# Reordered steps in the dense pipelines of L2, CV1, CV2 and CV3 on the vector, scalar and GpSimd engines

A Trainium2 kernel in raw Bass, reviewed for correctness before it was run.

## The reference

~~~python
import numpy as np
import jax
import jax.numpy as jnp
def _softmax(x, axis=-1):
    return jax.nn.softmax(x, axis=axis)
def _gelu(x):
    return jax.nn.gelu(x, approximate=True)
def _silu(x):
    return jax.nn.silu(x)
def _sigmoid(x):
    return jax.nn.sigmoid(x)
def _layernorm(x, axis=-1, eps=1e-05):
    m = jnp.mean(x, axis=axis, keepdims=True)
    v = jnp.var(x, axis=axis, keepdims=True)
    return (x - m) / jnp.sqrt(v + eps)
def _scatter_add(tgt, idx, src, axis=0):
    return tgt.at[idx].add(src)
def _segment_sum(src, seg, n):
    return jax.ops.segment_sum(src, seg, n)
kernel_name = 'mk_gnn_resnorm_d4_gnn_r64_220398'
def setup_inputs(seed: int=0):
    np.random.seed(seed)
    _w = jnp.asarray
    def _rec_inputs():
        import jax
        import jax.numpy as jnp
        _gk = jax.random.key(seed)
        x = -0.0003713 + 1 * jax.random.normal(jax.random.fold_in(_gk, 1), (50000, 128), jnp.float32)
        _s = jax.random.randint(jax.random.fold_in(_gk, 2), (6250,), 0, 50000, jnp.int32)
        _d = jax.random.randint(jax.random.fold_in(_gk, 3), (6250,), 0, 50000, jnp.int32)
        _loop = jnp.arange(50000, dtype=jnp.int32)
        src = jnp.concatenate([_s, _d, _loop])
        dst = jnp.concatenate([_d, _s, _loop])
        _o = jnp.argsort(dst, stable=True)
        src = src[_o]
        dst = dst[_o]
        return (x, src, dst)
    x, src, dst = _rec_inputs()
    def _L0_gnn_setup():
        import jax, jax.numpy as jnp
        import numpy as np
        N = 100000
        E = 12500
        D = 128
        OUT = 128
        key = jax.random.key(seed)
        k = jax.random.split(key, 6)
        x = jax.random.normal(k[0], (N, D), dtype=jnp.float32)
        edge_index = jax.random.randint(k[1], (2, E), 0, N, dtype=jnp.int64)
        Wl = jax.random.normal(k[2], (D, OUT), dtype=jnp.float32) / np.sqrt(D)
        bl = jax.random.normal(k[3], (OUT,), dtype=jnp.float32) * 0.01
        Wr = jax.random.normal(k[4], (D, OUT), dtype=jnp.float32) / np.sqrt(D)
        br = jax.random.normal(k[5], (OUT,), dtype=jnp.float32) * 0.01
        return {'x': x, 'edge_index': edge_index, 'Wl': Wl, 'bl': bl, 'Wr': Wr, 'br': br}
    _L0_gnn_all = _L0_gnn_setup()
    _L0_gnn_in = {k: v for k, v in _L0_gnn_all.items() if k in ('Wl', 'bl', 'Wr', 'br')}
    del _L0_gnn_all
    def _L1_gnn_setup():
        import jax, jax.numpy as jnp
        import numpy as np
        N_NODES = 50000
        N_EDGES = 9375
        DIM_H = 128
        LN_EPS = 1e-05
        def _layer_norm(x, gamma, beta):
            mu = jnp.mean(x, axis=-1, keepdims=True)
            var = jnp.mean(jnp.square(x - mu), axis=-1, keepdims=True)
            return gamma * (x - mu) * jax.lax.rsqrt(var + LN_EPS) + beta
        key = jax.random.key(seed)
        ks = jax.random.split(key, 8)
        s = 1.0 / np.sqrt(DIM_H)
        return {'nodes': jax.random.normal(ks[0], (N_NODES, DIM_H), jnp.float32), 'W_msg': jax.random.normal(ks[1], (DIM_H, DIM_H), jnp.float32) * s, 'b_msg': jnp.zeros((DIM_H,), jnp.float32), 'w_ih': jax.random.normal(ks[2], (3 * DIM_H, DIM_H), jnp.float32) * s, 'w_hh': jax.random.normal(ks[3], (3 * DIM_H, DIM_H), jnp.float32) * s, 'b_ih': jnp.zeros((3 * DIM_H,), jnp.float32), 'b_hh': jnp.zeros((3 * DIM_H,), jnp.float32), 'ln_gamma': jnp.ones((DIM_H,), jnp.float32), 'ln_beta': jnp.zeros((DIM_H,), jnp.float32), 'edge_src': jax.random.randint(ks[4], (N_EDGES,), 0, N_NODES, jnp.int32), 'edge_dst': jax.random.randint(ks[5], (N_EDGES,), 0, N_NODES, jnp.int32)}
    _L1_gnn_all = _L1_gnn_setup()
    _L1_gnn_in = {k: v for k, v in _L1_gnn_all.items() if k in ('W_msg', 'b_msg', 'w_ih', 'w_hh', 'b_ih', 'b_hh', 'ln_gamma', 'ln_beta')}
    del _L1_gnn_all
    def _L2_gnn_setup():
        import jax, jax.numpy as jnp
        import numpy as np
        N = 50000
        E = 12500
        IN_DIM = 128
        OUT_DIM = 128
        key = jax.random.key(seed)
        k1, k2, k3, k4, k5, k6 = jax.random.split(key, 6)
        x = jax.random.normal(k1, (N, IN_DIM), dtype=jnp.float32)
        edge_index = jax.random.randint(k2, (2, E), 0, N, dtype=jnp.int64)
        bound = 1.0 / np.sqrt(IN_DIM)
        w_self = jax.random.uniform(k3, (OUT_DIM, IN_DIM), minval=-bound, maxval=bound, dtype=jnp.float32)
        b_self = jax.random.uniform(k4, (OUT_DIM,), minval=-bound, maxval=bound, dtype=jnp.float32)
        w_neigh = jax.random.uniform(k5, (OUT_DIM, IN_DIM), minval=-bound, maxval=bound, dtype=jnp.float32)
        b_neigh = jax.random.uniform(k6, (OUT_DIM,), minval=-bound, maxval=bound, dtype=jnp.float32)
        return {'x': x, 'edge_index': edge_index, 'w_self': w_self, 'b_self': b_self, 'w_neigh': w_neigh, 'b_neigh': b_neigh}
    _L2_gnn_all = _L2_gnn_setup()
    _L2_gnn_in = {k: v for k, v in _L2_gnn_all.items() if k in ('w_self', 'b_self', 'w_neigh', 'b_neigh')}
    del _L2_gnn_all
    def _L3_gnn_setup():
        import jax, jax.numpy as jnp
        import numpy as np
        N = 10000
        E = 10000
        D = 128
        EPS = 1e-08
        def _gcn_conv(x, src, dst, deg_isqrt, W, b, n):
            h = x @ W
            norm = deg_isqrt[src] * deg_isqrt[dst]
            msgs = h[src] * norm[:, None]
            out = jax.ops.segment_sum(msgs, dst, num_segments=n)
            return out + b
        def _pairnorm_pn(x):
            norm = jnp.sqrt(jnp.sum(x * x, axis=1, keepdims=True)) + EPS
            return x / norm
        key = jax.random.key(seed)
        ks = jax.random.split(key, 8)
        x = jax.random.normal(ks[0], (N, D), dtype=jnp.float32)
        edge_index = jax.random.randint(ks[1], (2, E), 0, N, dtype=jnp.int64)
        scale = 1.0 / np.sqrt(D)
        W1 = jax.random.normal(ks[2], (D, D), dtype=jnp.float32) * scale
        b1 = jnp.zeros((D,), dtype=jnp.float32)
        W2 = jax.random.normal(ks[3], (D, D), dtype=jnp.float32) * scale
        b2 = jnp.zeros((D,), dtype=jnp.float32)
        W3 = jax.random.normal(ks[4], (D, D), dtype=jnp.float32) * scale
        b3 = jnp.zeros((D,), dtype=jnp.float32)
        return {'x': x, 'edge_index': edge_index, 'W1': W1, 'b1': b1, 'W2': W2, 'b2': b2, 'W3': W3, 'b3': b3}
    _L3_gnn_all = _L3_gnn_setup()
    _L3_gnn_in = {k: v for k, v in _L3_gnn_all.items() if k in ('W1', 'b1', 'W2', 'b2', 'W3', 'b3')}
    del _L3_gnn_all
    return {'x': x, 'src': src, 'dst': dst, 'L0_gnn_Wl': _L0_gnn_in['Wl'], 'L0_gnn_bl': _L0_gnn_in['bl'], 'L0_gnn_Wr': _L0_gnn_in['Wr'], 'L0_gnn_br': _L0_gnn_in['br'], 'L1_gnn_W_msg': _L1_gnn_in['W_msg'], 'L1_gnn_b_msg': _L1_gnn_in['b_msg'], 'L1_gnn_w_ih': _L1_gnn_in['w_ih'], 'L1_gnn_w_hh': _L1_gnn_in['w_hh'], 'L1_gnn_b_ih': _L1_gnn_in['b_ih'], 'L1_gnn_b_hh': _L1_gnn_in['b_hh'], 'L1_gnn_ln_gamma': _L1_gnn_in['ln_gamma'], 'L1_gnn_ln_beta': _L1_gnn_in['ln_beta'], 'L2_gnn_w_self': _L2_gnn_in['w_self'], 'L2_gnn_b_self': _L2_gnn_in['b_self'], 'L2_gnn_w_neigh': _L2_gnn_in['w_neigh'], 'L2_gnn_b_neigh': _L2_gnn_in['b_neigh'], 'L3_gnn_W1': _L3_gnn_in['W1'], 'L3_gnn_b1': _L3_gnn_in['b1'], 'L3_gnn_W2': _L3_gnn_in['W2'], 'L3_gnn_b2': _L3_gnn_in['b2'], 'L3_gnn_W3': _L3_gnn_in['W3'], 'L3_gnn_b3': _L3_gnn_in['b3']}
def reference(x, src, dst, L0_gnn_Wl, L0_gnn_bl, L0_gnn_Wr, L0_gnn_br, L1_gnn_W_msg, L1_gnn_b_msg, L1_gnn_w_ih, L1_gnn_w_hh, L1_gnn_b_ih, L1_gnn_b_hh, L1_gnn_ln_gamma, L1_gnn_ln_beta, L2_gnn_w_self, L2_gnn_b_self, L2_gnn_w_neigh, L2_gnn_b_neigh, L3_gnn_W1, L3_gnn_b1, L3_gnn_W2, L3_gnn_b2, L3_gnn_W3, L3_gnn_b3):
    import jax
    import jax.numpy as jnp
    def _L0_gnn_ref(x, edge_index, Wl, bl, Wr, br):
        import jax, jax.numpy as jnp
        import numpy as np
        N = 100000
        E = 12500
        D = 128
        OUT = 128
        n = x.shape[0]
        tgt = edge_index[0]
        nbr = edge_index[1]
        agg_sum = jax.ops.segment_sum(x[nbr], tgt, num_segments=n)
        deg = jax.ops.segment_sum(jnp.ones((edge_index.shape[1],), x.dtype), tgt, num_segments=n)
        agg = agg_sum / jnp.maximum(deg, 1.0)[:, None]
        out = jax.nn.relu(x @ Wl + bl + agg @ Wr + br)
        norm = jnp.linalg.norm(out, axis=1, keepdims=True) + 1e-06
        return out / norm
    def _L1_gnn_ref(nodes, W_msg, b_msg, w_ih, w_hh, b_ih, b_hh, ln_gamma, ln_beta, edge_src, edge_dst):
        import jax, jax.numpy as jnp
        import numpy as np
        N_NODES = 50000
        N_EDGES = 9375
        DIM_H = 128
        LN_EPS = 1e-05
        def _layer_norm(x, gamma, beta):
            mu = jnp.mean(x, axis=-1, keepdims=True)
            var = jnp.mean(jnp.square(x - mu), axis=-1, keepdims=True)
            return gamma * (x - mu) * jax.lax.rsqrt(var + LN_EPS) + beta
        n_nodes = nodes.shape[0]
        msg_e = nodes[edge_src] @ W_msg.T + b_msg
        messages = jax.ops.segment_sum(msg_e, edge_dst, num_segments=n_nodes)
        msg = messages + jnp.mean(nodes, axis=0)
        gi = msg @ w_ih.T + b_ih
        gh = nodes @ w_hh.T + b_hh
        i_r, i_z, i_n = jnp.split(gi, 3, axis=-1)
        h_r, h_z, h_n = jnp.split(gh, 3, axis=-1)
        r = jax.nn.sigmoid(i_r + h_r)
        z = jax.nn.sigmoid(i_z + h_z)
        n = jnp.tanh(i_n + r * h_n)
        h_next = (1.0 - z) * n + z * nodes
        out = _layer_norm(h_next, ln_gamma, ln_beta)
        out = out + messages
        return out
    def _L2_gnn_ref(x, edge_index, w_self, b_self, w_neigh, b_neigh):
        import jax, jax.numpy as jnp
        import numpy as np
        N = 50000
        E = 12500
        IN_DIM = 128
        OUT_DIM = 128
        src = edge_index[0]
        dst = edge_index[1]
        n = x.shape[0]
        agg = jax.ops.segment_sum(x[src], dst, num_segments=n)
        deg = jax.ops.segment_sum(jnp.ones((src.shape[0],), dtype=x.dtype), dst, num_segments=n)
        deg = jnp.maximum(deg, 1.0)[:, None]
        mean_neigh = agg / deg
        return x @ w_self.T + b_self + mean_neigh @ w_neigh.T + b_neigh
    def _L3_gnn_ref(x, edge_index, W1, b1, W2, b2, W3, b3):
        import jax, jax.numpy as jnp
        import numpy as np
        N = 10000
        E = 10000
        D = 128
        EPS = 1e-08
        def _gcn_conv(x, src, dst, deg_isqrt, W, b, n):
            h = x @ W
            norm = deg_isqrt[src] * deg_isqrt[dst]
            msgs = h[src] * norm[:, None]
            out = jax.ops.segment_sum(msgs, dst, num_segments=n)
            return out + b
        def _pairnorm_pn(x):
            norm = jnp.sqrt(jnp.sum(x * x, axis=1, keepdims=True)) + EPS
            return x / norm
        n = x.shape[0]
        loops = jnp.arange(n, dtype=edge_index.dtype)
        src = jnp.concatenate([edge_index[0], loops])
        dst = jnp.concatenate([edge_index[1], loops])
        deg = jax.ops.segment_sum(jnp.ones_like(dst, dtype=x.dtype), dst, num_segments=n)
        deg_isqrt = jnp.where(deg > 0, jax.lax.rsqrt(jnp.maximum(deg, 1.0)), 0.0)
        prev = x
        for W, b in ((W1, b1), (W2, b2)):
            x = _gcn_conv(x, src, dst, deg_isqrt, W, b, n)
            x = _pairnorm_pn(x)
            x = x + prev
            prev = x
            x = jax.nn.gelu(x, approximate=False)
        return _gcn_conv(x, src, dst, deg_isqrt, W3, b3, n)
    edge_index = jnp.stack([src, dst])
    x = _layernorm(x + _L0_gnn_ref(x, edge_index, L0_gnn_Wl, L0_gnn_bl, L0_gnn_Wr, L0_gnn_br), axis=-1)
    x = _layernorm(x + _L1_gnn_ref(x, L1_gnn_W_msg, L1_gnn_b_msg, L1_gnn_w_ih, L1_gnn_w_hh, L1_gnn_b_ih, L1_gnn_b_hh, L1_gnn_ln_gamma, L1_gnn_ln_beta, src, dst), axis=-1)
    x = _layernorm(x + _L2_gnn_ref(x, edge_index, L2_gnn_w_self, L2_gnn_b_self, L2_gnn_w_neigh, L2_gnn_b_neigh), axis=-1)
    x = _layernorm(x + _L3_gnn_ref(x, edge_index, L3_gnn_W1, L3_gnn_b1, L3_gnn_W2, L3_gnn_b2, L3_gnn_W3, L3_gnn_b3), axis=-1)
    return x
_drawn_inputs = setup_inputs
def setup_inputs(seed=0):
    import zlib
    import numpy as np
    out = dict(_drawn_inputs(seed))
    spreads = {'L1_gnn_b_msg': (0.0, 0.1),
     'L1_gnn_b_ih': (0.0, 0.27),
     'L1_gnn_b_hh': (0.0, 0.402),
     'L1_gnn_ln_gamma': (1.0, 0.2),
     'L1_gnn_ln_beta': (0.0, 0.1),
     'L3_gnn_b1': (0.0, 2.0),
     'L3_gnn_b2': (0.0, 0.8),
     'L3_gnn_b3': (0.0, 0.1)}
    factors = {'L0_gnn_bl': 64.0, 'L0_gnn_br': 64.0}
    for name, (base, spread) in spreads.items():
        noise = np.random.default_rng([zlib.crc32(name.encode()), seed]).standard_normal(out[name].shape)
        drawn = base * np.exp(spread * noise) if base else spread * noise
        out[name] = jnp.asarray(drawn.astype(out[name].dtype))
    for name, factor in factors.items():
        out[name] = (out[name] * factor).astype(out[name].dtype)
    return out
~~~

## The kernel before

This version passed the check below.

Parts that the change does not touch are left out, as marked.

~~~python
from contextlib import ExitStack
import concourse.bass as bass
from concourse import mybir
ALU = mybir.AluOpType
ACT = mybir.ActivationFunctionType
AX = mybir.AxisListType
F32 = mybir.dt.float32
F16 = mybir.dt.float16
BF16 = mybir.dt.bfloat16
I32 = mybir.dt.int32
P = 128
D = 128
N = 50000
E = 62500
A = 4
BLK = P * A
NB = -(-N // BLK)
LAST = N - BLK
SHIFT = ((NB - 1) * BLK - LAST) // A
COLS = NB * A
R = 6
S = 3
EP = 125
EJ = E // EP
C = 4
G2 = 2 * C
PR = 8
MAXR = -(-EJ // (2 * PR))
KP = MAXR * 2 * PR
MAXT = -(-E // (P * G2))
KC = MAXT * G2
TRASH = N
ZROWS = 6
ROWS = 396 * P
BIG = float(1 << 24)
FILL = -2.0 * BIG
HOT = 5
HJ = 25
L0, L1, L2, CV1, CV2, CV3 = range(6)
PHASES = 6
LN_EPS = 1e-5
NORM_EPS = {L0: 1e-6, CV1: 1e-8, CV2: 1e-8}
STAGES = {
# ... lines 44 to 88 left out
STORES = {L0: 2, L1: 2, L2: 2, CV1: 3, CV2: 2, CV3: 1}
NORMED = (L0, L1, L2, CV3)
FINAL = {L0: 6, L1: 9, L2: 5, CV1: 5, CV2: 5, CV3: 5}
DEPTH = 3
def stores_before(ph, slot):
    return 16 * sum(STORES[q] for q in range(ph)) * len(range(slot, NB, R))
def build(nc, x, src, dst, Wl, bl, Wr, br, W_msg, b_msg, w_ih, w_hh, b_ih, b_hh, gamma, beta,
          w_self, b_self, w_neigh, b_neigh, W1, b1, W2, b2, W3, b3, out):
    with ExitStack() as ctx:
        def sb(name, shape, dt=F32):
            return ctx.enter_context(nc.sbuf_tensor(name, shape, dt))
        def sem(name):
            return ctx.enter_context(nc.semaphore(name))
        def table(name, rows):
            return nc.dram_tensor(name, [rows, D], F32, kind="Internal").ap()
        x1, x2, y3, h1, y4, y5 = (table(n, N) for n in ("x1", "x2", "y3", "h1", "y4", "y5"))
        sums = [table("sum_even", ROWS), table("sum_odd", ROWS)]
        lists = nc.dram_tensor("lists", [P * KC + P * KP, 2], I32, kind="Internal").ap()
        OWN = [x, x1, x2, y3, h1, y3]
        SOURCE = [x, x1, x2, y3, y4, y5]
        RESULT = [x1, x2, y3, y4, y5, out]
# ... lines 110 to 125 left out
        BIAS = {L0: bl_, L2: bself_, CV1: bc1_, CV2: bc2_, CV3: bc3_}
# ... lines 127 to 135 left out
        SCALE = {L0: inv_s, L2: inv_d, CV1: dis, CV2: dis, CV3: dis}
        SEED = {L0: own_n, L1: own_n, L2: own_n1, CV1: own_n1, CV2: own_n1}
# ... lines 138 to 143 left out
        ROOMS = 3 * R + 13 * S
# ... lines 145 to 215 left out
        bank = [ctx.enter_context(nc.psum_tensor(f"bank{i}", [P, BLK], F32)) for i in range(8)]
# ... lines 217 to 281 left out
        def _(sp):
# ... lines 283 to 321 left out
            def store_h1(k):
                after(sp, "residual", CV1, k)
                alone(sp)
                sp.dma_start(rows_of(h1, k), res[:, k.s3, :]).then_inc(stored[k.slot], 16)
            def store_result(ph, k):
                if k.last():
# ... lines 328 to 331 left out
                alone(sp)
                sp.dma_start(rows_of(RESULT[ph], k), result[:, k.s3, :]).then_inc(stored[k.slot], 16)
            def store_seed(ph, k):
                after(sp, "seeded", ph, k)
# ... lines 336 to 357 left out
        def _(pool):
# ... lines 359 to 391 left out
            def deal(q, g, first=False):
                if not first:
                    pool.wait_ge(s_dealt[g], q * (16 * PR))
                    alone(pool)
                at_ = bass.ds(q * (2 * PR) + g * PR, PR)
                pool.tensor_copy(deal_now[:, g, :], deal_i[:, at_])
                pool.tensor_copy(pairs_now[:, g, :, :], pairs[:, at_, :]).then_inc(s_deal_staged, 1)
                pool.wait_ge(s_deal_staged, q * 2 + (g + 1))
                alone(pool)
                for j in range(PR):
                    pool.indirect_dma_start(lists, bass.IndirectOffsetOnAxis(ap=deal_now[:, g, j:j + 1], axis=0),
                                            pairs_now[:, g, j, :], None).then_inc(s_dealt[g], 16)
            deal(0, 0, first=True)
# ... lines 405 to 412 left out
            def gather(ph, q, g):
                pool.wait_ge(staged[ph], q * 2 + (g + 1))
                alone(pool)
                if not (isinstance(q, int) and q == 0):
                    pool.wait_ge(summed_eq[ph], q * 2 + (g - 1))
                    alone(pool)
                for c in range(C):
                    pool.indirect_dma_start(rows_in[:, g, c, :], None, SOURCE[ph],
                                            bass.IndirectOffsetOnAxis(ap=idx_now[:, g, c:c + 1], axis=0)
                                            ).then_inc(landed[ph][g], 16)
            def add(ph, q, g, first=False):
# ... lines 424 to 431 left out
                for c in range(C):
                    pool.indirect_dma_start(sums[ph % 2], bass.IndirectOffsetOnAxis(ap=to_now[:, room, c:c + 1], axis=0),
                                            rows_sum[:, room, c, :], None, compute_op=ALU.add).then_inc(added[ph], 16)
            def aggregate(ph):
                if ph == L0:
                    pool.wait_ge(s_zeroed, 32)
                else:
                    for slot in range(R):
                        pool.wait_ge(stored[slot], stores_before(ph, slot))
# ... lines 441 to 451 left out
                pool.memset(pass_mark[:, :], 0.0).then_inc(s_pass_done, 1)
            def power(ph, k, out_, in_, i, needs, gives):
                after(pool, needs, ph, k)
                pool.tensor_tensor(out_[:, k.slot, :], in_[:, k.slot, :], powers[:, i, :], ALU.pow).then_inc(stage[gives], 1)
            def prescale(k):
                after(pool, "own_added", L0, k)
                after(pool, "turned", L0, k.back(S))
                pool.tensor_tensor(v3(scaled[:, k.s3, :]), v3(sm[:, k.s3, :]), cols(SCALE[L0], k),
                                   ALU.mult).then_inc(stage["prescaled"], 1)
            def operand(ph, k):
                after_loads(pool, ph, k)
                after(pool, "residual", ph, k.back(R))
                if ph == L2:
                    pool.tensor_tensor(v3(extra[:, k.slot, :]), v3(own[:, k.slot, :]), each(BIAS[L2]),
                                       ALU.add).then_inc(stage["own_ready"], 1)
                    return
                pool.tensor_tensor(v3(extra[:, k.slot, :]), v3(own[:, k.slot, :]), cols(dis_inv, k),
                                   ALU.mult).then_inc(stage["own_ready"], 1)
            def seeds(ph, k):
                after(pool, "result", ph, k)
                after_stores(pool, ph, k.back(S))
                pool.tensor_tensor(v3(seed[:, k.s3, :]), v3(result[:, k.s3, :]), cols(SEED[ph], k),
                                   ALU.mult).then_inc(stage["seeded"], 1)
            def dense(ph):
                def step(k):
                    j = k.back(FINAL[ph] - 1)
                    if ph in NORMED and j.exists():
                        power(ph, j, rs, ve, 0, "var_eps", "rstd")
                    if k.exists():
                        if ph == L0:
                            prescale(k)
                        if ph in (L2, CV1, CV3):
                            operand(ph, k)
                    if ph in NORM_EPS and k.back(3).exists():
                        power(ph, k.back(3), nrm, ss, 1, "squared", "norm")
                    if ph in SEED and k.back(FINAL[ph] + 1).exists():
                        seeds(ph, k.back(FINAL[ph] + 1))
                steps(pool, step, FINAL[ph] + DEPTH)
            def dense_gru(k):
                if k.back(7).exists():
                    power(L1, k.back(7), rs_1, ve_1, 0, "var_eps1", "rstd1")
                j = k.back(3)
                if j.exists():
                    after_loads(pool, L1, j)
                    after(pool, "message", L1, j)
                    after(pool, "residual", L1, j.back(R))
                    pool.tensor_tensor(extra[:, j.slot, :], own[:, j.slot, :], scaled[:, j.s3, :],
                                       ALU.add).then_inc(stage["own_message"], 1)
                    after(pool, "own_message", L1, j)
                    pool.tensor_tensor(v3(extra[:, j.slot, :]), v3(extra[:, j.slot, :]), each(beta_),
                                       ALU.add).then_inc(stage["own_ready"], 1)
                j = k.back(4)
                if j.exists():
                    after(pool, "candidate", L1, j)
                    after(pool, "update", L1, j)
                    after(pool, "turned_out", L1, j)
                    after(pool, "state_turned", L1, j.back(S))
                    pool.tensor_tensor(kept[:, j.s3, :], own_T[:, j.slot, :], new[:, j.s3, :],
                                       ALU.subtract).then_inc(stage["old_less_new"], 1)
                    after(pool, "old_less_new", L1, j)
                    pool.tensor_tensor(kept[:, j.s3, :], kept[:, j.s3, :], update[:, j.s3, :],
                                       ALU.mult).then_inc(stage["kept"], 1)
                if k.back(8).exists():
                    power(L1, k.back(8), rs, ve, 0, "var_eps", "rstd")
            for ph in range(PHASES):
                aggregate(ph)
                if ph == L0:
                    pool.wait_ge(s_roots, 1)
                if ph == L1:
                    steps(pool, dense_gru, FINAL[ph] + DEPTH)
                else:
                    dense(ph)
        @block.tensor
        def _(pe):
# ... lines 526 to 561 left out
            def sum_equal(ph, q, g, first=False):
                room = g % 2
                pe.wait_ge(matched[ph], q * 2 + (g + 1))
                pe.wait_ge(landed[ph][room], q * (16 * C) + (16 * C if g >= 0 else 0))
                if not first:
                    pe.wait_ge(rows_out[ph], q * 2 + (g - 1))
# ... lines 568 to 572 left out
            def count_keys(ph, q, g, first=False):
                if ph == L0:
                    for c in range(C):
                        key_hist(q * G2 + (g * C + c), c % 2, first=first and c == 0)
            def aggregate(ph):
                keys(ph, 0, 0, first=True)
# ... lines 579 to 596 left out
            def turn(ph, k):
# ... lines 598 to 600 left out
                for a in range(A):
                    if ph in (L0, L2):
                        nc.tensor.transpose(sub(bank[k.two], a), sub(own[:, k.slot, :], a), ident[:, :])
                    last = nc.tensor.transpose(sub(bank[2 + k.two], a), sub(scaled[:, k.s3, :], a), ident[:, :])
                last.then_inc(stage["turned"], 1)
            def multiply(ph, k):
                after(pe, "turned_out", ph, k)
                if ph == L0:
                    after(pe, "relued", ph, k.back(2))
                else:
                    after(pe, "residual", ph, k.back(3 if ph in (CV1, CV2) else 2))
                into = product_bank(ph, k)
                w_sum = {L0: straight[:, 1, :], L2: weights_T[:, 8, :], CV1: straight[:, 2, :], CV2: straight[:, 3, :],
                         CV3: straight[:, 4, :]}[ph]
                w_own = {L0: straight[:, 0, :], L2: weights_T[:, 7, :]}.get(ph)
                for a in range(A):
                    if ph != L2:
# ... lines 618 to 622 left out
            def column_sums(k):
                after(pe, "result", L0, k)
                w = inv_n[:, 1:2] if k.last() else inv_n[:, 0:1]
                for a in range(A):
                    last = nc.tensor.matmul(bank[6][:, 0:1], sub(result[:, k.s3, :], a), w,
                                            start=isinstance(k.b, int) and k.b == 0 and a == 0, stop=True,
                                            skip_group_check=True)
                last.then_inc(stage["summed"], 1)
            def dense(ph):
                def step(k):
                    if k.back(1).exists():
                        turn(ph, k.back(1))
                    if k.back(2).exists():
                        multiply(ph, k.back(2))
                    if ph == L0 and k.back(6).exists():
                        column_sums(k.back(6))
                steps(pe, step, FINAL[ph] + DEPTH)
            def dense_gru(k):
# ... lines 641 to 648 left out
                if j.exists():
                    after(pe, "state", L1, j)
                    after(pe, "state_out", L1, j.back(1))
                    ahead = j.back(-3)
                    after(pe, "msg_out", L1, ahead if ahead.exists() else Blk(NB - 1, NB - 1, (NB - 1) // R))
                    for a in range(A):
                        last = nc.tensor.transpose(sub(bank[3], a), sub(kept[:, j.s3, :], a), ident[:, :])
# ... lines 656 to 687 left out
            for ph in range(PHASES):
                aggregate(ph)
                if ph == L1:
# ... lines 691 to 696 left out
                    steps(pe, dense_gru, FINAL[ph] + DEPTH)
                else:
                    dense(ph)
        @block.scalar
        def _(act):
# ... lines 702 to 719 left out
            def turned_out(ph, k):
                after(act, "turned", ph, k)
                if ph in (L0, L2):
                    after(act, "product", ph, k.back(R))
                    nc.scalar.copy(own_T[:, k.slot, :], bank[k.two][:, :])
                after(act, "product", ph, k.back(S))
                nc.scalar.copy(gT[:, k.s3, :], bank[2 + k.two][:, :]).then_inc(stage["turned_out"], 1)
            def prescale(ph, k):
                after_loads(act, ph, k)
                after(act, "turned", ph, k.back(S))
                for a in range(A):
                    last = nc.scalar.activation(sub(scaled[:, k.s3, :], a), sub(sm[:, k.s3, :], a), ACT.Copy,
                                                scale=col(SCALE[ph], k, a))
                last.then_inc(stage["prescaled"], 1)
            def squares(ph, k):
                after(act, "product", ph, k)
                rows = product_bank(ph, k)
                if ph == L0:
                    after(act, "residual", ph, k.back(S))
                    nc.scalar.activation(r[:, k.s3, :], rows[:, :], ACT.Relu).then_inc(stage["relued"], 1)
                    after(act, "relued", ph, k)
                    rows = r[:, k.s3, :]
                for a in range(A):
                    last = nc.scalar.activation(junk_sq[:, k.s3, a, :], sub(rows, a), ACT.Square,
                                                accum_out=ss[:, k.slot, a:a + 1])
                last.then_inc(stage["squared"], 1)
            def gelu(ph, k):
                after(act, "residual", ph, k)
                after(act, "result", ph, k.back(S))
                nc.scalar.activation(r[:, k.s3, :], res[:, k.s3, :], ACT.Gelu).then_inc(stage["gelued"], 1)
            def dense(ph):
                def step(k):
                    if ph in NORM_EPS and k.back(3).exists():
                        squares(ph, k.back(3))
                    if k.back(1).exists():
                        turned_out(ph, k.back(1))
                    if ph in (CV1, CV2) and k.back(4).exists():
                        gelu(ph, k.back(4))
                    if ph in (L2, CV3) and k.exists():
                        prescale(ph, k)
                if ph in (CV1, CV2):
                    nc.scalar.preload_act_table(ACT.Gelu)
                steps(act, step, FINAL[ph] + DEPTH)
            def dense_gru(k):
                if k.exists():
                    after(act, "turned", L1, k)
                    after(act, "gates_zn", L1, k.back(R))
                    after(act, "old_less_new", L1, k.back(R))
                    nc.scalar.copy(own_T[:, k.slot, :], bank[0][:, :])
                    after(act, "product", L1, k.back(S))
                    nc.scalar.copy(gT[:, k.s3, :], bank[1][:, :]).then_inc(stage["turned_out"], 1)
                j = k.back(6)
                if j.exists():
                    after(act, "state_turned", L1, j)
                    after(act, "stats1", L1, j.back(S))
                    after(act, "normed1", L1, j.back(S))
                    nc.scalar.copy(state[:, j.s3, :], bank[3][:, :]).then_inc(stage["state_out"], 1)
                j = k.back(4)
                if j.exists():
                    after(act, "candidate_in", L1, j)
                    after(act, "state", L1, j.back(S))
                    nc.scalar.activation(new[:, j.s3, :], cand[:, j.s3, :], ACT.Tanh, bias=gate_c[:, 2:3]
                                         ).then_inc(stage["candidate"], 1)
                j = k.back(7)
                if j.exists():
                    after(act, "shifted1", L1, j)
                    after(act, "state_out", L1, j)
                    after(act, "result", L1, j.back(S))
                    for a in range(A):
                        last = nc.scalar.activation(sub(res[:, j.s3, :], a), sub(state[:, j.s3, :], a), ACT.Identity,
                                                    bias=nb_1[:, j.slot, a:a + 1], scale=rs_1[:, j.slot, a:a + 1])
                    last.then_inc(stage["normed1"], 1)
                j = k.back(FINAL[L1] + 1)
                if j.exists():
                    after(act, "result", L1, j)
                    after_stores(act, L1, j.back(S))
                    for a in range(A):
                        last = nc.scalar.activation(sub(seed[:, j.s3, :], a), sub(result[:, j.s3, :], a), ACT.Copy,
                                                    scale=col(SEED[L1], j, a))
                    last.then_inc(stage["seeded"], 1)
# ... lines 800 to 814 left out
            for ph in range(PHASES):
# ... lines 816 to 820 left out
                if ph == L1:
                    act.wait_ge(s_gate_c, 1)
                    nc.scalar.preload_act_table(ACT.Sigmoid)
                    steps(act, dense_gru, FINAL[ph] + DEPTH)
                else:
                    dense(ph)
        @block.vector
        def _(dve):
# ... lines 829 to 833 left out
            V = nc.vector
# ... lines 835 to 858 left out
            link(V.tensor_copy(rank, place_i))
            link(V.tensor_scalar(place_f[0:EP, :], rank[0:EP, 0:EJ], 65536.0, -BIG, ALU.mult, ALU.add))
            for i in range(2):
                last = V.tensor_tensor(pack[i][0:EP, :], place_f[0:EP, :], ends_f[i][0:EP, :], ALU.add)
            link(last)
            for i in range(2):
                last = V.tensor_tensor(pack[i][0:EP, :], pack[i][0:EP, :], differ[0:EP, :], ALU.mult)
            link(last)
            link(V.tensor_scalar(place_f[0:EP, :], differ[0:EP, :], -FILL, FILL, ALU.mult, ALU.add))
            for i in range(2):
                last = V.tensor_tensor(pack[i][0:EP, :], pack[i][0:EP, :], place_f[0:EP, :], ALU.add)
# ... lines 870 to 874 left out
            with dve.Fori(0, deals) as q:
                for h in range(2):
# ... lines 877 to 880 left out
                    for i in range(2):
                        V.tensor_copy(packed[i][:, bass.ds(q * (2 * PR) + h * PR, PR)], top8[:, i, :])
                    for i in range(2):
                        last = V.match_replace(pack[i], top8[:, i, :], pack[i], FILL)
# ... lines 885 to 948 left out
            def key_hot(c, slot, first=False):
                if not first:
                    dve.wait_ge(s_key_hist, c - 1)
                for d in range(2):
                    V.tensor_scalar(hot_lane[:, 2 * slot + d, :], lane_f[:, :], key_lane[d][:, bass.ds(c, 1)], None, ALU.is_equal)
                    last = V.tensor_scalar(hot_col[:, 2 * slot + d, :], col_f[:, :], key_col[d][:, bass.ds(c, 1)], None,
                                           ALU.is_equal)
                last.then_inc(s_key_hot, 1)
            def count_keys(ph, q, g, first=False):
                if ph == L0:
                    for c in range(C):
                        key_hot(q * G2 + (g * C + c), c % 2, first=first and c < 2)
            def numbers():
                dve.wait_ge(s_key_hist, turns * G2)
# ... lines 963 to 977 left out
                dve.wait_ge(s_sqrt, 1)
                link(V.reciprocal(dis[:, :], dis_inv[:, :]))
                link(V.tensor_tensor(dis[:, :], dis[:, :], deg_gcn[:, :], ALU.mult))
                link(V.tensor_tensor(dis_inv[:, :], dis_inv[:, :], dis[:, :], ALU.add))
                link(V.tensor_scalar(dis_inv[:, :], dis_inv[:, :], 0.5, None, ALU.mult))
                V.reciprocal(dis[:, :], dis_inv[:, :]).then_inc(s_roots, 1)
            def stage_in(ph, q, g, first=False):
                key = 0 if ph == L0 else 1
                at_ = bass.ds(q * G2 + g * C, C)
                if not first:
                    dve.wait_ge(landed[ph][g], q * (16 * C))
                V.tensor_copy(idx_now[:, g, :], gidx[:, key, at_])
                V.tensor_copy(key_now[:, g, :], key_f[:, key, at_]).then_inc(staged[ph], 1)
            def match(ph, q, g, first=False):
# ... lines 992 to 999 left out
                for c in range(C):
                    n = (c + 1) * P
                    last = V.scalar_tensor_tensor(out=junk[:, c, 0:n], in0=equal[:, room, c, 0:n], scalar=1.0,
                                                  in1=earlier[:, c, 0:n], op0=ALU.mult, op1=ALU.mult,
                                                  accum_out=n_earlier[:, room, c:c + 1])
                last.then_inc(picked[ph], 1)
# ... lines 1006 to 1008 left out
                dve.wait_ge(picked[ph], q * 8 + (4 * g + 2))
                V.tensor_tensor(pick[:, room, 2, :], pick[:, room, 0, :], pick[:, room, 1, :], ALU.mult).then_inc(picked[ph], 1)
                dve.wait_ge(picked[ph], q * 8 + (4 * g + 3))
                V.tensor_tensor(pick[:, room, 0, :], pick[:, room, 2, :], key_now[:, room, :], ALU.add).then_inc(picked[ph], 1)
# ... lines 1013 to 1016 left out
            def aggregate(ph):
# ... lines 1018 to 1036 left out
                if ph == L0:
                    numbers()
            def row_stats(ph, k, rows, bn6, tag=""):
                for a in range(A):
                    last = V.bn_stats(bn6[:, k.slot, a, :], sub(rows, a))
                last.then_inc(stage["stats" + tag], 1)
            def mean_variance(ph, k, bn6, mv, tag=""):
                after(dve, "stats" + tag, ph, k)
                alone(dve)
                for a in range(A):
                    last = V.bn_aggr(mv[:, k.slot, a, :], bn6[:, k.slot, a, :])
                last.then_inc(stage["aggr" + tag], 1)
            def variance_eps(ph, k, mv, ve, tag=""):
                after(dve, "aggr" + tag, ph, k)
                V.tensor_scalar(ve[:, k.slot, :], mv[:, k.slot, :, 1], LN_EPS, None, ALU.add).then_inc(stage["var_eps" + tag], 1)
            def shift(ph, k, mv, rs, nb, tag=""):
                V.scalar_tensor_tensor(out=nb[:, k.slot, :], in0=mv[:, k.slot, :, 0], scalar=-1.0, in1=rs[:, k.slot, :],
                                       op0=ALU.mult, op1=ALU.mult).then_inc(stage["shifted" + tag], 1)
            def norm_eps(ph, k):
                after(dve, "norm", ph, k)
                V.tensor_scalar(nrm_e[:, k.slot, :], nrm[:, k.slot, :], NORM_EPS[ph], None, ALU.add).then_inc(stage["norm_eps"], 1)
            def norm_inv(ph, k):
                after(dve, "norm_eps", ph, k)
                V.reciprocal(nrm_inv[:, k.slot, :], nrm_e[:, k.slot, :]).then_inc(stage["norm_inv"], 1)
            def residual_scaled(ph, k):
                x_ = extra[:, k.slot, :] if ph == CV1 else own[:, k.slot, :]
                after(dve, "norm_inv", ph, k)
                if ph == L0:
                    after(dve, "squared", ph, k)
                    rows = r[:, k.s3, :]
                else:
                    after(dve, "product", ph, k)
                    after(dve, "gelued", ph, k.back(S))
                    rows = product_bank(ph, k)
                if ph == CV1:
                    after(dve, "own_ready", ph, k)
                    after_stores(dve, ph, k.back(S))
                for a in range(A):
                    last = V.scalar_tensor_tensor(out=sub(res[:, k.s3, :], a), in0=sub(rows, a),
                                                  scalar=nrm_inv[:, k.slot, a:a + 1], in1=sub(x_, a),
                                                  op0=ALU.mult, op1=ALU.add)
                last.then_inc(stage["residual"], 1)
            def residual(ph, k):
                after(dve, "product", ph, k)
                after(dve, "own_ready", ph, k)
                V.tensor_tensor(res[:, k.s3, :], product_bank(ph, k)[:, :], extra[:, k.slot, :],
                                ALU.add).then_inc(stage["residual"], 1)
            def finish(ph, k):
                if ph in NORMED:
                    after(dve, "shifted", ph, k)
                else:
                    after(dve, "gelued", ph, k)
                if ph in SEED:
                    after(dve, "seeded", ph, k.back(S))
                if ph == L0:
                    after(dve, "summed", ph, k.back(S))
                after_stores(dve, ph, k.back(S))
                rs_ = (rsd if ph == L2 else rs)[:, k.slot, :]
                for a in range(A):
                    if ph in NORMED:
                        last = V.tensor_scalar(sub(result[:, k.s3, :], a), sub(res[:, k.s3, :], a), rs_[:, a:a + 1],
                                               nb[:, k.slot, a:a + 1], ALU.mult, ALU.add)
                    else:
                        last = V.tensor_scalar(sub(result[:, k.s3, :], a), sub(r[:, k.s3, :], a), col(dis, k, a), None, ALU.mult)
                last.then_inc(stage["result"], 1)
            def own_added(k):
                after_loads(dve, L0, k)
                for a in range(A):
                    last = V.scalar_tensor_tensor(out=sub(sm[:, k.s3, :], a), in0=sub(own[:, k.slot, :], a),
                                                  scalar=col(own_n, k, a), in1=sub(sm[:, k.s3, :], a),
                                                  op0=ALU.mult, op1=ALU.add)
                last.then_inc(stage["own_added"], 1)
            def prescale(ph, k):
                after_loads(dve, ph, k)
                after(dve, "turned", ph, k.back(S))
                for a in range(A):
                    last = V.tensor_scalar(sub(scaled[:, k.s3, :], a), sub(sm[:, k.s3, :], a), col(dis, k, a), None, ALU.mult)
                last.then_inc(stage["prescaled"], 1)
            def dense_normed(ph):
                end = FINAL[ph]
                def step(k):
                    if ph == L0 and k.back(end - 2).exists():
                        norm_eps(ph, k.back(end - 2))
                    if k.back(end - 1).exists():
                        mean_variance(ph, k.back(end - 1), bn6, mv)
                    if ph == L0 and k.back(end - 2).exists():
                        norm_inv(ph, k.back(end - 2))
                    j = k.back(end)
                    if j.exists():
                        after(dve, "rstd", ph, j)
                        if ph == L2:
                            V.tensor_tensor(rsd[:, j.slot, :], rs[:, j.slot, :], dis[:, bass.ds(j.b * A, A)],
                                            ALU.mult).then_inc(stage["rstd_dis"], 1)
                        else:
                            shift(ph, j, mv, rs, nb)
                    if k.back(end - 1).exists():
                        variance_eps(ph, k.back(end - 1), mv, ve)
                    if ph == L0 and k.exists():
                        own_added(k)
                    if ph == L2 and j.exists():
                        after(dve, "rstd_dis", ph, j)
                        shift(ph, j, mv, rsd, nb)
                    if k.back(end - 2).exists():
                        if ph == L0:
                            residual_scaled(ph, k.back(end - 2))
                        else:
                            residual(ph, k.back(end - 2))
                    if j.exists():
                        finish(ph, j)
                    if k.back(end - 2).exists():
                        after(dve, "residual", ph, k.back(end - 2))
                        row_stats(ph, k.back(end - 2), res[:, k.back(end - 2).s3, :], bn6)
                steps(dve, step, end + DEPTH)
            def dense_gelu(ph):
                def step(k):
                    if k.back(4).exists():
                        norm_eps(ph, k.back(4))
                    if k.exists():
                        prescale(ph, k)
                    if k.back(4).exists():
                        norm_inv(ph, k.back(4))
                    if k.back(5).exists():
                        finish(ph, k.back(5))
                    if k.back(4).exists():
                        residual_scaled(ph, k.back(4))
                steps(dve, step, FINAL[ph] + DEPTH)
            def dense_gru(k):
                hidden, inner, outer, end = k.back(4), k.back(7), k.back(8), k.back(9)
                if hidden.exists():
                    j = hidden
                    after(dve, "gates_rh", L1, j)
                    after(dve, "reset", L1, j)
                    after(dve, "candidate", L1, j.back(S))
                    V.scalar_tensor_tensor(out=cand[:, j.s3, :], in0=bank[5][:, :], scalar=gate_b[:, 1, 2:3],
                                           in1=r[:, j.s3, :], op0=ALU.add, op1=ALU.mult).then_inc(stage["reset_hidden"], 1)
                if inner.exists():
                    mean_variance(L1, inner, bn6_1, mv_1, "1")
                if hidden.exists():
                    j = hidden
                    after(dve, "gates_zn", L1, j)
                    after(dve, "reset_hidden", L1, j)
                    V.tensor_tensor(cand[:, j.s3, :], cand[:, j.s3, :], bank[7][:, :], ALU.add).then_inc(stage["candidate_in"], 1)
                if inner.exists():
                    variance_eps(L1, inner, mv_1, ve_1, "1")
                if outer.exists():
                    j = outer
                    after(dve, "normed1", L1, j)
                    V.tensor_tensor(v3(res[:, j.s3, :]), v3(res[:, j.s3, :]), each(gamma_), ALU.mult).then_inc(stage["scaled1"], 1)
                j = k.back(1)
                if j.exists():
# ... lines 1187 to 1189 left out
                    for a in range(A):
                        last = V.scalar_tensor_tensor(out=sub(scaled[:, j.s3, :], a), in0=rows_bc[:, bmsg_, :],
                                                      scalar=col(deg_d, j, a), in1=sub(bank[2], a), op0=ALU.mult, op1=ALU.add)
                    last.then_inc(stage["message"], 1)
                if outer.exists():
                    j = outer
                    after(dve, "scaled1", L1, j)
                    after(dve, "own_ready", L1, j)
                    V.tensor_tensor(res[:, j.s3, :], res[:, j.s3, :], extra[:, j.slot, :], ALU.add).then_inc(stage["residual"], 1)
                if end.exists():
                    after(dve, "rstd", L1, end)
                    shift(L1, end, mv, rs, nb)
                if inner.exists():
                    after(dve, "rstd1", L1, inner)
                    shift(L1, inner, mv_1, rs_1, nb_1, "1")
                if outer.exists():
                    after(dve, "residual", L1, outer)
                    row_stats(L1, outer, res[:, outer.s3, :], bn6)
                j = k.back(5)
                if j.exists():
# ... lines 1210 to 1212 left out
                if outer.exists():
                    mean_variance(L1, outer, bn6, mv)
                if end.exists():
                    finish(L1, end)
                if outer.exists():
                    variance_eps(L1, outer, mv, ve)
                j = k.back(6)
                if j.exists():
                    after(dve, "state_out", L1, j)
                    row_stats(L1, j, state[:, j.s3, :], bn6_1, "1")
            for ph in range(PHASES):
                if ph == L1:
# ... lines 1225 to 1232 left out
                elif ph in NORMED:
                    dense_normed(ph)
                else:
                    dense_gelu(ph)
_INS = ['x', 'src', 'dst', 'L0_gnn_Wl', 'L0_gnn_bl', 'L0_gnn_Wr', 'L0_gnn_br', 'L1_gnn_W_msg', 'L1_gnn_b_msg',
# ... lines 1238 to 1240 left out
def kernel(**inputs):
# ... lines 1242 to 1247 left out
    for name in _INS:
        a = _np.ascontiguousarray(inputs[name])
        arrays[f"in_{name}_dram"] = a
        args.append(nc.dram_tensor(f"in_{name}_dram", a.shape, _mybir.dt.from_np(a.dtype), kind="ExternalInput").ap())
    args.append(nc.dram_tensor("out_0_dram", (N, D), _mybir.dt.float32, kind="ExternalOutput").ap())
# ... lines 1253 to 1256 left out
~~~

## The change

The change reorders work inside one pipeline step so that the operation other engines wait for comes earlier. In L2 and CV3 the vector engine adds the residual first, which frees the product bank for the tensor engine before the layer-norm bookkeeping runs. An explicit wait on `result` three blocks back now guards the `res` ring. In CV1 and CV2 the scalar engine evacuates the transposes before it squares the product, and GpSimd writes seeds before it takes the norm's power. L0 keeps its old order, and `dense_normed` is split into two branches for that purpose.

~~~diff
--- before.py
+++ after.py
@@ -481,12 +481,14 @@
                         if ph == L0:
                             prescale(k)
                         if ph in (L2, CV1, CV3):
                             operand(ph, k)
-                    if ph in NORM_EPS and k.back(3).exists():
+                    if ph == L0 and k.back(3).exists():
                         power(ph, k.back(3), nrm, ss, 1, "squared", "norm")
                     if ph in SEED and k.back(FINAL[ph] + 1).exists():
                         seeds(ph, k.back(FINAL[ph] + 1))
+                    if ph in (CV1, CV2) and k.back(3).exists():
+                        power(ph, k.back(3), nrm, ss, 1, "squared", "norm")
                 steps(pool, step, FINAL[ph] + DEPTH)
             def dense_gru(k):
                 if k.back(7).exists():
                     power(L1, k.back(7), rs_1, ve_1, 0, "var_eps1", "rstd1")
@@ -748,12 +750,14 @@
                 after(act, "result", ph, k.back(S))
                 nc.scalar.activation(r[:, k.s3, :], res[:, k.s3, :], ACT.Gelu).then_inc(stage["gelued"], 1)
             def dense(ph):
                 def step(k):
-                    if ph in NORM_EPS and k.back(3).exists():
+                    if ph == L0 and k.back(3).exists():
                         squares(ph, k.back(3))
                     if k.back(1).exists():
                         turned_out(ph, k.back(1))
+                    if ph in (CV1, CV2) and k.back(3).exists():
+                        squares(ph, k.back(3))
                     if ph in (CV1, CV2) and k.back(4).exists():
                         gelu(ph, k.back(4))
                     if ph in (L2, CV3) and k.exists():
                         prescale(ph, k)
@@ -1076,8 +1080,9 @@
                                                   scalar=nrm_inv[:, k.slot, a:a + 1], in1=sub(x_, a),
                                                   op0=ALU.mult, op1=ALU.add)
                 last.then_inc(stage["residual"], 1)
             def residual(ph, k):
+                after(dve, "result", ph, k.back(S))
                 after(dve, "product", ph, k)
                 after(dve, "own_ready", ph, k)
                 V.tensor_tensor(res[:, k.s3, :], product_bank(ph, k)[:, :], extra[:, k.slot, :],
                                 ALU.add).then_inc(stage["residual"], 1)
@@ -1114,39 +1119,47 @@
                 last.then_inc(stage["prescaled"], 1)
             def dense_normed(ph):
                 end = FINAL[ph]
                 def step(k):
-                    if ph == L0 and k.back(end - 2).exists():
-                        norm_eps(ph, k.back(end - 2))
-                    if k.back(end - 1).exists():
-                        mean_variance(ph, k.back(end - 1), bn6, mv)
-                    if ph == L0 and k.back(end - 2).exists():
-                        norm_inv(ph, k.back(end - 2))
-                    j = k.back(end)
-                    if j.exists():
-                        after(dve, "rstd", ph, j)
-                        if ph == L2:
-                            V.tensor_tensor(rsd[:, j.slot, :], rs[:, j.slot, :], dis[:, bass.ds(j.b * A, A)],
-                                            ALU.mult).then_inc(stage["rstd_dis"], 1)
-                        else:
+                    early, late, j = k.back(end - 2), k.back(end - 1), k.back(end)
+                    if ph == L0:
+                        if early.exists():
+                            norm_eps(ph, early)
+                        if late.exists():
+                            mean_variance(ph, late, bn6, mv)
+                        if early.exists():
+                            norm_inv(ph, early)
+                        if j.exists():
+                            after(dve, "rstd", ph, j)
                             shift(ph, j, mv, rs, nb)
-                    if k.back(end - 1).exists():
-                        variance_eps(ph, k.back(end - 1), mv, ve)
-                    if ph == L0 and k.exists():
-                        own_added(k)
-                    if ph == L2 and j.exists():
-                        after(dve, "rstd_dis", ph, j)
-                        shift(ph, j, mv, rsd, nb)
-                    if k.back(end - 2).exists():
-                        if ph == L0:
-                            residual_scaled(ph, k.back(end - 2))
-                        else:
-                            residual(ph, k.back(end - 2))
+                        if late.exists():
+                            variance_eps(ph, late, mv, ve)
+                        if k.exists():
+                            own_added(k)
+                        if early.exists():
+                            residual_scaled(ph, early)
+                    else:
+                        if early.exists():
+                            residual(ph, early)
+                        if late.exists():
+                            mean_variance(ph, late, bn6, mv)
+                        if j.exists():
+                            after(dve, "rstd", ph, j)
+                            if ph == L2:
+                                V.tensor_tensor(rsd[:, j.slot, :], rs[:, j.slot, :], dis[:, bass.ds(j.b * A, A)],
+                                                ALU.mult).then_inc(stage["rstd_dis"], 1)
+                            else:
+                                shift(ph, j, mv, rs, nb)
+                        if late.exists():
+                            variance_eps(ph, late, mv, ve)
+                        if ph == L2 and j.exists():
+                            after(dve, "rstd_dis", ph, j)
+                            shift(ph, j, mv, rsd, nb)
                     if j.exists():
                         finish(ph, j)
-                    if k.back(end - 2).exists():
-                        after(dve, "residual", ph, k.back(end - 2))
-                        row_stats(ph, k.back(end - 2), res[:, k.back(end - 2).s3, :], bn6)
+                    if early.exists():
+                        after(dve, "residual", ph, early)
+                        row_stats(ph, early, res[:, early.s3, :], bn6)
                 steps(dve, step, end + DEPTH)
             def dense_gelu(ph):
                 def step(k):
                     if k.back(4).exists():
~~~

## The check

The check is the build for the chip, then a run in the instruction-level simulator with its race detector on. The run must end, and the outputs must be finite and agree with the reference within bounds. The ways it can end:

A. it passes
B. a data race: two accesses to the same memory (SBUF, PSUM or DRAM) that nothing orders, a PSUM bank conflict among them
C. a semaphore race: a wait that different increments can meet, or an increment or clear that is not ordered with a wait and can change what the wait sees
D. deadlock or hang: instructions wait on each other for ever, whether the build finds the cycle, the simulator stops, or the run times out
E. NaN or inf turns up in an output or on the way
F. wrong values: finite, but they differ from the reference by more than the check allows
G. a read of memory that was never written or still holds another tile's data, or an access out of bounds
H. the build refuses the kernel: no space, an operand or instruction that the hardware rules do not allow, or a check of the builder such as low-precision accumulation
I. the chip stops the program with an error

## The review, before the run

**L0.** Expanding the new `ph == L0` branches gives the old order on all three engines. On the vector engine that is `norm_eps`, `mean_variance`, `norm_inv`, `shift`, `variance_eps`, `own_added`, `residual_scaled`, `finish`, `row_stats`. L0 is unchanged.

**`res` in L2 and CV3: the least trusted place.** With `end = 5`, vector step k now opens with `residual(k-3)`, which overwrites the third-ring place of block k-6. The last reader there is `finish(k-6)`, issued in step k-1. Formerly the `stats` wait in `mean_variance(k-4)` stood between the two and covered this same-engine write after read. That wait now comes later. The added `after(dve, "result", ph, k.back(S))` names exactly k-6, whose increment rides on the last of the four reads in `finish`. `row_stats(k-6)` ran in step k-3, before that increment.

The new wait cannot block for ever, because the awaited increment lies one step earlier in the same stream. Blocks 0 to 2 pass a missing block to `after`, as `gelu` already does. `residual` is called only for L2 and CV3, and both increment `result`. Only the vector engine increments that semaphore.

**Small tiles in L2 and CV3.**
- `mv`, `ve`, `rs`, `rsd`, `nb` and `bn6` have six slots and keep their relative order.
- `variance_eps(k-4)` still follows the wait on `rstd(k-5)`, so `ve` is not rewritten under GpSimd.
- `shift` still waits for `rstd_dis` in L2, and `finish` waits for `shifted`.
- `row_stats` waits for `residual`.

**Deadlock in L2 and CV3.** The new edge is `residual(k-3)` before `var_eps(k-4)`.
- `residual(k-3)` needs `own_ready(k-3)` from GpSimd step k-3.
- It also needs `product(k-3)` from tensor step k-1. That needs `turned_out(k-3)` from scalar step k-2 and `residual(k-5)` from vector step k-2.
- GpSimd step k waits for `var_eps(k-4)`, but nothing above depends on GpSimd step k.
- `finish` followed `residual` within a step before as well, so store and load dependencies are no tighter.

**Scalar order in CV1 and CV2.** `squares(k-3)` now waits behind `turned_out(k-1)`.
- `turned(k-1)` comes from tensor step k. It needs `prescaled(k-1)` (vector step k-1) and the earlier `multiply(k-3)`, hence `residual(k-6)`.
- Vector step k-1 needs `norm(k-5)`, hence `squared(k-5)` from scalar step k-2.
- `squared(k-3)` is first consumed in vector step k+1, so no cycle closes.

**GpSimd order in CV1 and CV2.** `norm(k-3)` now follows `seeds(k-6)`.
- `seeds(k-6)` needs `result(k-6)` from vector step k-1 and the stores of k-9.
- `finish(k-6)` already waits for those same stores, and `norm(k-3)` is consumed only in step k+1.
- CV1 also waits for the stores of k-3 in `residual_scaled(k)` at vector step k+4. Their `seeds` run in GpSimd step k+3 and need only vector step k+2.

**PSUM.** The Trainium skill's PSUM page says two engines on one bank and quadrant at once raise an error.
- In CV1 and CV2, `multiply(k)` waits for `residual(k-3)`. That follows `norm_inv`, `norm` and `squared`, so it covers both the scalar and the vector read.
- It never relied on `turned_out` implying `squared`.
- In L2 and CV3, `multiply(k)` waits for `residual(k-2)`, the only reader of that bank.
- The transpose banks keep their waits.

**Rings on the moved operations.**
- `ss` and `nrm` are reused after six blocks. `squares(k)` sees `product(k)`, hence `residual(k-3)`, hence `norm(k-6)` and `norm_eps(k-6)`.
- `gT` is still guarded by `product` of `k.back(S)`.
- `extra` is guarded by `residual` of `k.back(R)`, which now arrives earlier.

**Shared `stored[slot]` counts.** A store of k+6 needs `finish(k+6)`, which needs `seeded(k+3)`, so GpSimd's wait on block k is already past. In CV1 the `h1` store needs all stores of k+3, including its seed. No wait can be met by a later increment.

**Build, values, reads.** There are no new operands, shapes or dtypes, and the arithmetic is the same. The extra wait has the same form as existing ones. Every tile is still written before it is read.

A 91%, B 4%, C 1%, D 2%, E 0.5%, F 0.5%, G 0.3%, H 0.5%, I 0.2%.

Forecast: A

## The result

The version passed the check.

## An earlier try

An earlier version of this change failed with a data race:

~~~text
RaceCondition: Single-core race (core 0)
WRITE(arena) without proper synchronization with prior op READ(arena) which is DVE instruction #8391, but this WRITE is only synchronized with DVE instructions through #8390.
Prior Instruction I-17223 : DVE TensorScalarPtr wait:S[shifted]>=197 out=[dt.float32@arena_set+18432:[[29184, 128], [1, 128]]] in=[dt.float32@arena_set+16896:[[29184, 128], [1, 128]], dt.float32@rsd_set:[[24, 128], [1, 1]], dt.float32@nb_set:[[24, 128], [1, 1]]] op0=AluOpType.mult reverse0=False op1=AluOpType.add reverse1=False apply_transpose=False is_tensor_scalar_addr=False is_scalar_tensor_tensor=False is_tensor_tensor_scan=False negate_second_output=False 
Current Instruction I-17234 : DVE TensorTensor wait:S[own_ready]>=102 out=[dt.float32@arena_set+16896:[[29184, 128], [1, 512]]] in=[dt.float32@bank5_set:[[512, 128], [1, 512]], dt.float32@arena_set+7680:[[29184, 128], [1, 512]]] op=AluOpType.add  update:S[residual]++1
~~~

From that version to this one:

~~~diff
--- before.py
+++ after.py
@@ -1075,18 +1075,19 @@
                 if ph == CV1:
                     after(dve, "own_ready", ph, k)
                     after_stores(dve, ph, k.back(S))
                 for a in range(A):
                     last = V.scalar_tensor_tensor(out=sub(res[:, k.s3, :], a), in0=sub(rows, a),
                                                   scalar=nrm_inv[:, k.slot, a:a + 1], in1=sub(x_, a),
                                                   op0=ALU.mult, op1=ALU.add)
                 last.then_inc(stage["residual"], 1)
             def residual(ph, k):
+                after(dve, "result", ph, k.back(S))
                 after(dve, "product", ph, k)
                 after(dve, "own_ready", ph, k)
                 V.tensor_tensor(res[:, k.s3, :], product_bank(ph, k)[:, :], extra[:, k.slot, :],
                                 ALU.add).then_inc(stage["residual"], 1)
             def finish(ph, k):
                 if ph in NORMED:
                     after(dve, "shifted", ph, k)
                 else:
                     after(dve, "gelued", ph, k)
~~~

## Which parts matter

Each of these was run through the same check:

- the change without its part at lines 485 to 485 (from `if ph in NORM_EPS and k.back(3).exists():`) of the kernel before: failed with a data race ("RaceCondition: Single-core race (core 0) / WRITE(nrm) without proper synchronization with prior op WRITE(nrm) which is Pool instruction #2305, but this WRITE is only synchronized with Pool instructions through #2300. / Prior Instruction I-4416 :  PL TensorTensor wait:S[squared]>=99 out=[dt.float32@nrm_set:[[24, 128], [1, 4]]] in=[dt.float32@ss_set:[[24, 128], [1, 4]], dt.float32@powers_set+4:[[8, 128], [1, 4]]] op=AluOpType.pow  update:S[norm]++1")
- the change without its part at lines 489 to 489 (from `steps(pool, step, FINAL[ph] + DEPTH)`) of the kernel before: deadlocked ("DeadlockException: Deadlock detected! / simulate(): machine quiescent with 9 timeline(s) still parked — deadlock: /   core 0 I-11854: parked on SemWait { wait: SyncWait { sync_type: semaphore, id: 111, ant_name: Some("residual"), wait_mode: sem_ge_imm, wait_value: Some(295), wait_reg: None }, receive_overhead_ns: 8 }")
- the change without its part at lines 1118 to 1148 (from `if ph == L0 and k.back(end - 2).exists():`) of the kernel before: passed the check

## Why

**The `res` ring in L2 and CV3.** Vector step k writes `res` for block k-3 in `residual`. `finish` of block k-6 read the same third in step k-1.

The earlier try had the new order without `after(dve, "result", ph, k.back(S))`, and it failed. The race text can be counted out with NB = 98. `shifted>=197` is 98 (L0) + 98 (L1) + 1, so the read is `finish` of block 0 in L2. `own_ready>=102` is 98 (L1) + 4, so the write is `residual` of block 3 in L2. Both sides name `arena_set+16896`. The blocks are S = 3 apart and the engine is the same, yet program order alone did not satisfy the race detector.

The old order had no such line and passed. There `mean_variance(k-4)` came first and waited for `stats`. `row_stats(k-4)` had signalled it in step k-1, after `finish(k-6)`, so that wait covered the read. Moving `residual` to the front took the cover away.

The added wait names the right event: `result` is incremented by the last of the four reads in `finish`. Waiting on `stats` of `k.back(S)` would be too early, because `row_stats(k-6)` ran in step k-3 (not run).

The wait also does no harm in the old order: the change without the `dense_normed` rewrite passed. It cannot block for ever, since its increment lies one step earlier in the same stream.

**The moved power on GpSimd.** The two edits are one move, and each half alone fails.

With the old condition `if ph in NORM_EPS` kept and the new lines added, CV1 and CV2 call `power(..., "squared", "norm")` twice per block. The run reports a write-after-write race on `nrm`. `squared>=99` is 98 (L0) + 1, so the earlier write is for block 0 of CV1. The later instruction is not printed; the second call for that block fits.

With the new lines left out, CV1 and CV2 have no power call at all. In code order, GpSimd should issue it for block 0 in its step 3. The vector engine's `norm_eps` for block 0 stands in its step 4, ahead of `residual_scaled` in that step. `norm` is not raised in CV1, so the vector engine stops there. The printed waiter wants `residual` >= 295, which is 3 × 98 + 1: the residual of block 0 in CV1. This is a missing producer, not a cycle. Which engine that waiter is, and what the other eight timelines wait for, is not printed.

These two runs show that the move must be whole. They say nothing against the new place itself, which the passing version covers.

**PSUM in CV1 and CV2.** `squares` now runs after `turned_out`. If `product_bank`, left out above, returns to a bank after three blocks in CV1 and CV2, the product bank stays safe because `multiply` waits for `residual` of `k.back(3)`. That residual follows `norm_inv`, `norm` and `squared`, so both the scalar and the vector read are behind it. No run isolates this.

**What stays open.** The scalar half of the change was not run apart. The bodies of `after`, `alone`, `steps` and `product_bank` are left out above, so the counts assume that stage semaphores add up over phases; the printed values fit that. No timing is shown, so whether the new order is faster is not settled.

## On a chip

The order of `residual` after `finish` and of the product banks rests on semaphores in the code, not on simulator timing. Nothing shown tells whether the chip would corrupt `res` without the new wait: the VectorE page measures stale same-engine reads after writes, not a write after a read. The PSUM page says a collision on the chip raises an error and ends with status 1004, and that near the edge of the overlap a read can return wrong data without the error; no chip run is shown.

## The review in hindsight

The forecast was right. The deciding step was the paragraph on `res`: it called that the least trusted place, saw that "the `stats` wait in `mean_variance(k-4)` stood between the two", and matched the new wait to the last read in `finish`. The earlier try failed at exactly that pair, for blocks 0 and 3 of L2.

One step is inexact. On the scalar order it says "`squared(k-3)` is first consumed in vector step k+1". The first waiter is GpSimd's `power` in its own step k; vector step k+1 consumes `norm`. The conclusion survives, because `operand(k)` (in CV1, where it stood there before too) and `seeds(k-6)` stand before `power` in that step. In the code as printed, the next step's `own_ready(k+1)` is wanted only by `residual_scaled(k+1)` in vector step k+5. A deadlock argument should still pass through the GpSimd queue explicitly.

The review also did not spell out that the removed `NORM_EPS` condition and the added CV1/CV2 lines must give exactly one call per block in each of L0, CV1 and CV2. Both partial runs turned on that count.

## What to carry to other kernels

When an instruction moves earlier in an engine's stream, list the waits it used to stand behind: one of them may have been covering a ring that it overwrites, even against a read on the same engine. Replace the lost cover with a wait on the event that the last reader of the old contents raises, at the ring's distance, and check this for each engine that reads them. When a call moves within a step, count the calls per block in each phase on the producing engine: two gave a write race here, and none left the waiters parked for ever.
